# Reworked semaphore waits for slot and buffer reuse in the send, gather, table-store and segment-max passes of the graph network kernel

A Trainium2 kernel in raw Bass, reviewed for correctness before it was run.

## The reference

~~~python
import numpy as np
import jax
import jax.numpy as jnp
def _softmax(x, axis=-1):
    return jax.nn.softmax(x, axis=axis)
def _gelu(x):
    return jax.nn.gelu(x, approximate=True)
def _silu(x):
    return jax.nn.silu(x)
def _sigmoid(x):
    return jax.nn.sigmoid(x)
def _layernorm(x, axis=-1, eps=1e-05):
    m = jnp.mean(x, axis=axis, keepdims=True)
    v = jnp.var(x, axis=axis, keepdims=True)
    return (x - m) / jnp.sqrt(v + eps)
def _scatter_add(tgt, idx, src, axis=0):
    return tgt.at[idx].add(src)
def _segment_sum(src, seg, n):
    return jax.ops.segment_sum(src, seg, n)
kernel_name = 'mk_gnn_resnorm_d4_gnn_r32_dee1c2'
def setup_inputs(seed: int=0):
    np.random.seed(seed)
    _w = jnp.asarray
    def _rec_inputs():
        import jax
        import jax.numpy as jnp
        _gk = jax.random.key(seed)
        x = -0.0002117 + 1 * jax.random.normal(jax.random.fold_in(_gk, 1), (3125, 256), jnp.float32)
        _s = jax.random.randint(jax.random.fold_in(_gk, 2), (25000,), 0, 3125, jnp.int32)
        _d = jax.random.randint(jax.random.fold_in(_gk, 3), (25000,), 0, 3125, jnp.int32)
        _loop = jnp.arange(3125, dtype=jnp.int32)
        src = jnp.concatenate([_s, _d, _loop])
        dst = jnp.concatenate([_d, _s, _loop])
        _o = jnp.argsort(dst, stable=True)
        src = src[_o]
        dst = dst[_o]
        edge_attr_8 = -0.00019784 + 0.999804 * jax.random.normal(jax.random.fold_in(_gk, 12), (53125, 8), jnp.float32)
        edge_type_16 = jax.random.randint(jax.random.fold_in(_gk, 14), (53125,), 0, 16, jnp.int32)
        edge_weight = jax.random.uniform(jax.random.fold_in(_gk, 15), (53125,), jnp.float32, 0.0, 1)
        return (x, src, dst, edge_attr_8, edge_type_16, edge_weight)
    x, src, dst, edge_attr_8, edge_type_16, edge_weight = _rec_inputs()
    def _L0_gnn_setup():
        import jax, jax.numpy as jnp
        import numpy as np
        N_NODES = 3125
        N_EDGES = 100000
        D_IN = 256
        D_OUT = 256
        key = jax.random.key(seed)
        k1, k2, k3, k4, k5 = jax.random.split(key, 5)
        X = jax.random.normal(k1, (N_NODES, D_IN), dtype=jnp.float32)
        edge_row = jax.random.randint(k2, (N_EDGES,), 0, N_NODES, dtype=jnp.int32)
        edge_col = jax.random.randint(k3, (N_EDGES,), 0, N_NODES, dtype=jnp.int32)
        edge_val = jax.random.uniform(k4, (N_EDGES,), dtype=jnp.float32)
        W = jax.random.normal(k5, (D_OUT, D_IN), dtype=jnp.float32) * (6.0 / (D_IN + D_OUT)) ** 0.5
        b = jnp.zeros((D_OUT,), dtype=jnp.float32)
        return {'X': X, 'edge_row': edge_row, 'edge_col': edge_col, 'edge_val': edge_val, 'W': W, 'b': b}
    _L0_gnn_all = _L0_gnn_setup()
    _L0_gnn_in = {k: v for k, v in _L0_gnn_all.items() if k in ('W', 'b')}
    del _L0_gnn_all
    def _L1_gnn_setup():
        import jax, jax.numpy as jnp
        import numpy as np
        N = 3125
        E = 25000
        FEAT = 256
        HEADS = 8
        HEAD_DIM = FEAT // HEADS
        SCALING = HEAD_DIM ** (-0.5)
        key = jax.random.key(seed)
        ks = jax.random.split(key, 8)
        w_scale = (2.0 / (FEAT + FEAT)) ** 0.5
        return {'nfeat': jax.random.normal(ks[0], (N, FEAT), dtype=jnp.float32), 'attn_bias': jax.random.normal(ks[1], (E, HEADS), dtype=jnp.float32), 'Wq': jax.random.normal(ks[2], (FEAT, FEAT), dtype=jnp.float32) * w_scale, 'Wk': jax.random.normal(ks[3], (FEAT, FEAT), dtype=jnp.float32) * w_scale, 'Wv': jax.random.normal(ks[4], (FEAT, FEAT), dtype=jnp.float32) * w_scale, 'Wo': jax.random.normal(ks[5], (FEAT, FEAT), dtype=jnp.float32) * w_scale, 'src': jax.random.randint(ks[6], (E,), 0, N, dtype=jnp.int32), 'dst': jax.random.randint(ks[7], (E,), 0, N, dtype=jnp.int32)}
    _L1_gnn_all = _L1_gnn_setup()
    _L1_gnn_in = {k: v for k, v in _L1_gnn_all.items() if k in ('Wq', 'Wk', 'Wv', 'Wo')}
    del _L1_gnn_all
    def _L2_gnn_setup():
        import jax, jax.numpy as jnp
        import numpy as np
        N_NODES = 50000
        N_EDGES = 25000
        HDIM = 256
        NUMRELS = 16
        def _gru_cell(x, h, w_ih, w_hh, b_ih, b_hh):
            gi = x @ w_ih.T + b_ih
            gh = h @ w_hh.T + b_hh
            i_r, i_z, i_n = jnp.split(gi, 3, axis=-1)
            h_r, h_z, h_n = jnp.split(gh, 3, axis=-1)
            r = jax.nn.sigmoid(i_r + h_r)
            z = jax.nn.sigmoid(i_z + h_z)
            n = jnp.tanh(i_n + r * h_n)
            return (1.0 - z) * n + z * h
        key = jax.random.key(seed)
        ks = jax.random.split(key, 9)
        h = jax.random.normal(ks[0], (N_NODES, HDIM), dtype=jnp.float32)
        relvectors = jax.random.normal(ks[1], (NUMRELS, HDIM), dtype=jnp.float32)
        s = 1.0 / np.sqrt(HDIM)
        w_ih = jax.random.uniform(ks[2], (3 * HDIM, HDIM), minval=-s, maxval=s, dtype=jnp.float32)
        w_hh = jax.random.uniform(ks[3], (3 * HDIM, HDIM), minval=-s, maxval=s, dtype=jnp.float32)
        b_ih = jax.random.uniform(ks[4], (3 * HDIM,), minval=-s, maxval=s, dtype=jnp.float32)
        b_hh = jax.random.uniform(ks[5], (3 * HDIM,), minval=-s, maxval=s, dtype=jnp.float32)
        edge_src = jax.random.randint(ks[6], (N_EDGES,), 0, N_NODES, dtype=jnp.int32)
        edge_dst = jax.random.randint(ks[7], (N_EDGES,), 0, N_NODES, dtype=jnp.int32)
        edge_rel = jax.random.randint(ks[8], (N_EDGES,), 0, NUMRELS, dtype=jnp.int32)
        return {'h': h, 'relvectors': relvectors, 'w_ih': w_ih, 'w_hh': w_hh, 'b_ih': b_ih, 'b_hh': b_hh, 'edge_src': edge_src, 'edge_dst': edge_dst, 'edge_rel': edge_rel}
    _L2_gnn_all = _L2_gnn_setup()
    _L2_gnn_in = {k: v for k, v in _L2_gnn_all.items() if k in ('relvectors', 'w_ih', 'w_hh', 'b_ih', 'b_hh')}
    del _L2_gnn_all
    def _L3_gnn_setup():
        import jax, jax.numpy as jnp
        import numpy as np
        N_NODES = 50000
        def gcn_conv(x, src, dst, W, b):
            N = x.shape[0]
            h = x @ W
            ones = jnp.ones(dst.shape, dtype=h.dtype)
            deg = jax.ops.segment_sum(ones, dst, num_segments=N) + 1.0
            dinv = jax.lax.rsqrt(deg)
            norm = dinv[src] * dinv[dst]
            agg = jax.ops.segment_sum(h[src] * norm[:, None], dst, num_segments=N)
            agg = agg + h * (dinv * dinv)[:, None]
            return agg + b
        key = jax.random.key(seed)
        ks = jax.random.split(key, 8)
        in_dim, mid_dim, out_dim, fc_mid, proj_dim = (256, 128, 64, 128, 256)
        n_edges = 25000
        x = jax.random.normal(ks[0], (N_NODES, in_dim), dtype=jnp.float32)
        edge_index = jax.random.randint(ks[1], (2, n_edges), 0, N_NODES, dtype=jnp.int64)
        def glorot(k, fan_in, fan_out):
            lim = np.sqrt(6.0 / (fan_in + fan_out)).astype(np.float32)
            return jax.random.uniform(k, (fan_in, fan_out), jnp.float32, -lim, lim)
        return {'x': x, 'edge_index': edge_index, 'W1': glorot(ks[2], in_dim, mid_dim), 'b1': jnp.zeros((mid_dim,), jnp.float32), 'W2': glorot(ks[3], mid_dim, out_dim), 'b2': jnp.zeros((out_dim,), jnp.float32), 'fc1_w': glorot(ks[4], out_dim, fc_mid), 'fc1_b': jnp.zeros((fc_mid,), jnp.float32), 'fc2_w': glorot(ks[5], fc_mid, proj_dim), 'fc2_b': jnp.zeros((proj_dim,), jnp.float32)}
    _L3_gnn_all = _L3_gnn_setup()
    _L3_gnn_in = {k: v for k, v in _L3_gnn_all.items() if k in ('W1', 'b1', 'W2', 'b2', 'fc1_w', 'fc1_b', 'fc2_w', 'fc2_b')}
    del _L3_gnn_all
    return {'x': x, 'src': src, 'dst': dst, 'edge_attr_8': edge_attr_8, 'edge_type_16': edge_type_16, 'edge_weight': edge_weight, 'L0_gnn_W': _L0_gnn_in['W'], 'L0_gnn_b': _L0_gnn_in['b'], 'L1_gnn_Wq': _L1_gnn_in['Wq'], 'L1_gnn_Wk': _L1_gnn_in['Wk'], 'L1_gnn_Wv': _L1_gnn_in['Wv'], 'L1_gnn_Wo': _L1_gnn_in['Wo'], 'L2_gnn_relvectors': _L2_gnn_in['relvectors'], 'L2_gnn_w_ih': _L2_gnn_in['w_ih'], 'L2_gnn_w_hh': _L2_gnn_in['w_hh'], 'L2_gnn_b_ih': _L2_gnn_in['b_ih'], 'L2_gnn_b_hh': _L2_gnn_in['b_hh'], 'L3_gnn_W1': _L3_gnn_in['W1'], 'L3_gnn_b1': _L3_gnn_in['b1'], 'L3_gnn_W2': _L3_gnn_in['W2'], 'L3_gnn_b2': _L3_gnn_in['b2'], 'L3_gnn_fc1_w': _L3_gnn_in['fc1_w'], 'L3_gnn_fc1_b': _L3_gnn_in['fc1_b'], 'L3_gnn_fc2_w': _L3_gnn_in['fc2_w'], 'L3_gnn_fc2_b': _L3_gnn_in['fc2_b']}
def reference(x, src, dst, edge_attr_8, edge_type_16, edge_weight, L0_gnn_W, L0_gnn_b, L1_gnn_Wq, L1_gnn_Wk, L1_gnn_Wv, L1_gnn_Wo, L2_gnn_relvectors, L2_gnn_w_ih, L2_gnn_w_hh, L2_gnn_b_ih, L2_gnn_b_hh, L3_gnn_W1, L3_gnn_b1, L3_gnn_W2, L3_gnn_b2, L3_gnn_fc1_w, L3_gnn_fc1_b, L3_gnn_fc2_w, L3_gnn_fc2_b):
    import jax
    import jax.numpy as jnp
    def _L0_gnn_ref(X, edge_row, edge_col, edge_val, W, b):
        import jax, jax.numpy as jnp
        import numpy as np
        N_NODES = 3125
        N_EDGES = 100000
        D_IN = 256
        D_OUT = 256
        msgs = edge_val[:, None] * X[edge_col]
        h = jax.ops.segment_sum(msgs, edge_row, num_segments=N_NODES)
        return h @ W.T + b
    def _L1_gnn_ref(nfeat, attn_bias, Wq, Wk, Wv, Wo, src, dst):
        import jax, jax.numpy as jnp
        import numpy as np
        N = 3125
        E = 25000
        FEAT = 256
        HEADS = 8
        HEAD_DIM = FEAT // HEADS
        SCALING = HEAD_DIM ** (-0.5)
        n = nfeat.shape[0]
        q = (nfeat @ Wq.T).reshape(n, HEADS, HEAD_DIM) / SCALING
        k = (nfeat @ Wk.T).reshape(n, HEADS, HEAD_DIM)
        v = (nfeat @ Wv.T).reshape(n, HEADS, HEAD_DIM)
        attn = jnp.einsum('ehd,ehd->eh', k[src], q[dst])
        attn = attn + attn_bias
        m = jax.ops.segment_max(attn, dst, num_segments=n)
        a = jnp.exp(attn - m[dst])
        s = jax.ops.segment_sum(a, dst, num_segments=n)
        a = a / s[dst]
        out = jax.ops.segment_sum(v[src] * a[:, :, None], dst, num_segments=n)
        return out.reshape(n, FEAT) @ Wo.T
    def _L2_gnn_ref(h, relvectors, w_ih, w_hh, b_ih, b_hh, edge_src, edge_dst, edge_rel):
        import jax, jax.numpy as jnp
        import numpy as np
        N_NODES = 50000
        N_EDGES = 25000
        HDIM = 256
        NUMRELS = 16
        def _gru_cell(x, h, w_ih, w_hh, b_ih, b_hh):
            gi = x @ w_ih.T + b_ih
            gh = h @ w_hh.T + b_hh
            i_r, i_z, i_n = jnp.split(gi, 3, axis=-1)
            h_r, h_z, h_n = jnp.split(gh, 3, axis=-1)
            r = jax.nn.sigmoid(i_r + h_r)
            z = jax.nn.sigmoid(i_z + h_z)
            n = jnp.tanh(i_n + r * h_n)
            return (1.0 - z) * n + z * h
        msg = h[edge_src] + relvectors[edge_rel]
        red = jax.ops.segment_sum(msg, edge_dst, num_segments=h.shape[0])
        return _gru_cell(red, h, w_ih, w_hh, b_ih, b_hh)
    def _L3_gnn_ref(x, edge_index, W1, b1, W2, b2, fc1_w, fc1_b, fc2_w, fc2_b):
        import jax, jax.numpy as jnp
        import numpy as np
        N_NODES = 50000
        def gcn_conv(x, src, dst, W, b):
            N = x.shape[0]
            h = x @ W
            ones = jnp.ones(dst.shape, dtype=h.dtype)
            deg = jax.ops.segment_sum(ones, dst, num_segments=N) + 1.0
            dinv = jax.lax.rsqrt(deg)
            norm = dinv[src] * dinv[dst]
            agg = jax.ops.segment_sum(h[src] * norm[:, None], dst, num_segments=N)
            agg = agg + h * (dinv * dinv)[:, None]
            return agg + b
        src, dst = (edge_index[0], edge_index[1])
        h = jax.nn.relu(gcn_conv(x, src, dst, W1, b1))
        h = jax.nn.relu(gcn_conv(h, src, dst, W2, b2))
        h = h @ fc1_w + fc1_b
        h = h @ fc2_w + fc2_b
        return h
    edge_index = jnp.stack([src, dst])
    x = _layernorm(x + _L0_gnn_ref(x, src, dst, edge_weight, L0_gnn_W, L0_gnn_b), axis=-1)
    x = _layernorm(x + _L1_gnn_ref(x, edge_attr_8, L1_gnn_Wq, L1_gnn_Wk, L1_gnn_Wv, L1_gnn_Wo, src, dst), axis=-1)
    x = _layernorm(x + _L2_gnn_ref(x, L2_gnn_relvectors, L2_gnn_w_ih, L2_gnn_w_hh, L2_gnn_b_ih, L2_gnn_b_hh, src, dst, edge_type_16), axis=-1)
    x = _layernorm(x + _L3_gnn_ref(x, edge_index, L3_gnn_W1, L3_gnn_b1, L3_gnn_W2, L3_gnn_b2, L3_gnn_fc1_w, L3_gnn_fc1_b, L3_gnn_fc2_w, L3_gnn_fc2_b), axis=-1)
    return x
_drawn_inputs = setup_inputs
def setup_inputs(seed=0):
    import zlib
    import numpy as np
    out = dict(_drawn_inputs(seed))
    spreads = {'L0_gnn_b': (0.0, 0.1),
     'L3_gnn_b1': (0.0, 0.299),
     'L3_gnn_b2': (0.0, 0.1),
     'L3_gnn_fc1_b': (0.0, 0.1),
     'L3_gnn_fc2_b': (0.0, 0.1)}
    factors = {'L2_gnn_b_ih': 8.0, 'L2_gnn_b_hh': 8.0}
    for name, (base, spread) in spreads.items():
        noise = np.random.default_rng([zlib.crc32(name.encode()), seed]).standard_normal(out[name].shape)
        drawn = base * np.exp(spread * noise) if base else spread * noise
        out[name] = jnp.asarray(drawn.astype(out[name].dtype))
    for name, factor in factors.items():
        out[name] = (out[name] * factor).astype(out[name].dtype)
    return out
~~~

## The kernel before

This version passed the check below.

Parts that the change does not touch are left out, as marked.

~~~python
from contextlib import ExitStack
import concourse.bass as bass
from concourse import mybir
F32 = mybir.dt.float32
I32 = mybir.dt.int32
ALU = mybir.AluOpType
ACT = mybir.ActivationFunctionType
AX = mybir.AxisListType
P = 128
EPS = 1e-5
BIG = float(2**100)
RECW = 13
R_SRC, R_DST, R_TYPE, R_W, R_POS, R_BIAS = 0, 1, 2, 3, 4, 5
U = 8
PR = 4
GRP = 16
class Link:
    def __init__(self, eng, sem, done=0, turn=None, per_turn=0):
        self.eng, self.sem, self.done, self.turn, self.per_turn, self.n = eng, sem, done, turn, per_turn, 0
    def __call__(self, ins):
        self.n += 1
        ins.then_inc(self.sem, 1)
# ... lines 23 to 26 left out
def gnn_kernel(nc, x, src, dst, edge_attr, edge_type, edge_weight, w0, b0, wq, wk, wv, wo, rel,
               w_ih, w_hh, b_ih, b_hh, w1, b1, w2, b2, fc1_w, fc1_b, fc2_w, fc2_b, out, debug=None):
    N, D = x.shape
    E, H = edge_attr.shape
    NREL = rel.shape[0]
    D1, D2, DF = w1.shape[1], w2.shape[1], fc1_w.shape[1]
    DH = D // H
    NB = -(-N // P)
    NLAST = N - (NB - 1) * P
    EC = E // P
    EREST = E - EC * P
    T = -(-(-(-E // P) + NB - 1) // GRP) * GRP
    TURNS = T // U
    SCALE = float(DH) ** 0.5
    assert D == 256 and H * GRP == P and EREST < P
    tab_rec = nc.dram_tensor("tab_rec", (E + P, RECW), I32, kind="Internal").ap()
    MW = D + 1
    tab_m = nc.dram_tensor("tab_m", (E + P, MW), F32, kind="Internal").ap()
    tab_k = nc.dram_tensor("tab_k", (NB * P, D), F32, kind="Internal").ap()
    tab_v = nc.dram_tensor("tab_v", (NB * P, D), F32, kind="Internal").ap()
    tab_x = nc.dram_tensor("tab_x", (NB * P, D), F32, kind="Internal").ap()
    tab_h1 = nc.dram_tensor("tab_h1", (NB * P, D1), F32, kind="Internal").ap()
    tab_h2 = nc.dram_tensor("tab_h2", (NB * P, D2), F32, kind="Internal").ap()
    with ExitStack() as ctx:
        def sb(name, shape, dt=F32):
            return ctx.enter_context(nc.sbuf_tensor(name, shape, dt))
        def sem(name):
            return ctx.enter_context(nc.semaphore(name))
        X = sb("X", [P, NB * D])
        ACCW = 272
        acc = sb("acc", [P, NB * ACCW])
        Q = sb("Q", [P, NB * D])
        S = sb("S", [P, T * H])
# ... lines 60 to 63 left out
        NWT = 10 + 2 * (3 * D // P)
        WT = sb("WT", [P, 2, NWT * P])
# ... lines 66 to 69 left out
        REL = sb("REL", [NREL, D])
        BO = {}
# ... lines 72 to 78 left out
        G = sb("G", [P, U, D + 4])
# ... lines 80 to 106 left out
        A = sb("A", [P, D])
        AT = sb("AT", [P, 2, P])
        XS = sb("XS", [P, D])
        XT = sb("XT", [P, 2, P])
        Y = sb("Y", [P, D])
        KV = sb("KV", [P, 2 * D])
# ... lines 113 to 121 left out
        ms = sb("ms", [P, P])
        mrow = sb("mrow", [P, GRP, H + 1])
        padr = sb("padr", [P, RECW], I32)
        rest = acc[:, (EC + 1) * RECW:]
# ... lines 126 to 138 left out
        PS = [ctx.enter_context(nc.psum_tensor(f"PS{i}", [P, 512], F32)) for i in range(8)]
# ... lines 140 to 148 left out
        v_set, pe_set = s_("v_set"), s_("pe_set")
        tabs = s_("tabs")
        N_W = 5 * 1 + 2 + 5 + 7
        passed = sem("passed")
        block = ctx.enter_context(nc.Block())
        def rows(ap, n):
            return ap.rearrange("(a n) -> a n", a=1)
        class Pass:
            def __init__(self, name, table, width, weighted=False):
                self.name, self.table, self.w, self.weighted = name, table, width, weighted
                self.idx = sem(name + "_idx")
                self.rows = ROWS
                self.used = sem(name + "_used")
                self.oh = sem(name + "_oh") if name not in ("keys", "vals") else None
                self.added = sem(name + "_added")
        NORMS = ["n1", "n2", "n3", "n5"]
        ROWS = [sem(f"rows{u}") for u in range(U)]
        pm = Pass("send", tab_m, MW)
        p0 = Pass("take", tab_m, D)
        pk = Pass("keys", tab_k, D)
# ... lines 169 to 172 left out
        ORDER = [pm, pk, pv, p2, pc1, pc2]
        for n, p in enumerate(ORDER):
            p.base = 16 * TURNS * n
        p0.rows, p0.base = [sem(f"taken{u}") for u in range(U)], 0
        def settle(eng):
            eng.sem_inc(passed, 1)
        @block.gpsimd
        def _(pool):
# ... lines 181 to 183 left out
            pool.memset(ones[:, :], 1.0).then_inc(consts, 1)
            pool.iota(iota_i[:, :], [[1, 512]], base=0, channel_multiplier=0).then_inc(blank, 1)
            pool.wait_ge(blank, 4)
            pool.affine_select(out=ident[:, :], in_=ident[:, :], compare_op=ALU.not_equal, fill=1.0, base=0,
                               pattern=[[-1, P]], channel_multiplier=1).then_inc(consts, 1)
            pool.affine_select(out=tri[:, :], in_=tri[:, :], compare_op=ALU.is_ge, fill=0.0, base=0,
                               pattern=[[1, NB]], channel_multiplier=-1).then_inc(consts, 1)
            pool.tensor_copy(iota_f[:, :], iota_i[:, :]).then_inc(consts, 1)
            pool.wait_ge(blank, 4)
            pool.affine_select(out=triP[:, :], in_=triP[:, :], compare_op=ALU.is_gt, fill=0.0, base=0,
                               pattern=[[1, P]], channel_multiplier=-1).then_inc(consts, 1)
            with pool.Fori(0, TURNS) as i:
                for u in range(U):
                    if u % (U // 2) == 0:
                        pool.wait_ge(pm.idx, i * 2 + (u // (U // 2) + 1))
                    pool.wait_ge(pm.oh, i * U + (u + 1))
                    settle(pool)
                    pool.indirect_dma_start(tab_m[0:E, :], bass.IndirectOffsetOnAxis(ap=idx[:, u:u + 1], axis=0),
                                            G[:, u, :MW], None, bounds_check=E - 1, oob_is_err=False
                                            ).then_inc(pm.rows[u], 16)
            def gathers(p, ready, count):
                pool.wait_ge(ready, count)
                with pool.Fori(0, TURNS) as i:
                    for u in range(U):
                        if u % (U // 2) == 0:
                            pool.wait_ge(p.idx, i * 2 + (u // (U // 2) + 1))
                        pool.wait_ge(p.used, i * U + (u + 1))
                        settle(pool)
                        pool.indirect_dma_start(G[:, u, :p.w], None, p.table,
                                                bass.IndirectOffsetOnAxis(ap=idx[:, u:u + 1], axis=0)
                                                ).then_inc(p.rows[u], 16)
            gathers(pk, tabs, 16 * 2 * NB)
            gathers(pv, tabs, 16 * 2 * NB)
            gathers(p2, tabs, 16 * 3 * NB)
            gathers(pc1, tabs, 16 * 4 * NB)
            gathers(pc2, tabs, 16 * 5 * NB)
        @block.sync
        def _(sp):
# ... lines 222 to 225 left out
            sp.dma_start(X[0:NLAST, (NB - 1) * D:NB * D], x[nx:N, :]).then_inc(ld_x, 16)
            for to, of in ((in_dst, dst), (in_src, src), (in_typ, edge_type), (in_w, edge_weight)):
                sp.dma_start(to[:, 0:EC], of[0:EC * P].rearrange("(p t) -> p t", t=EC)).then_inc(ld_e, 16)
                sp.dma_start(to[0:EREST, EC:EC + 1],
                             of[EC * P:E].rearrange("(p t) -> p t", t=1)).then_inc(ld_e, 16)
            sp.dma_start(in_att[:, 0:EC * H], edge_attr[0:EC * P, :].rearrange("(p t) h -> p (t h)", t=EC)
                         ).then_inc(ld_e, 16)
            sp.dma_start(in_att[0:EREST, EC * H:(EC + 1) * H], edge_attr[EC * P:E, :]).then_inc(ld_e, 16)
            sp.wait_ge(recs_done, 2)
            sp.dma_start(tab_rec[0:EC * P, :].rearrange("(p t) c -> p t c", t=EC), recs[:, 0:EC, :]
                         ).then_inc(rec_out, 16)
            sp.dma_start(tab_rec[EC * P:E, :], recs[0:EREST, EC, :]).then_inc(rec_out, 16)
            sp.dma_start(tab_rec[E:E + P, :], padr[:, :]).then_inc(rec_out, 16)
            sp.wait_ge(s_("pad_m"), 1)
            sp.dma_start(tab_m[E:E + P, :], G[:, 0, 0:MW]).then_inc(rec_out, 16)
            sp.wait_ge(rec_out, 64)
            sp.wait_ge(v_set, 3)
            with sp.Fori(0, T) as t:
                first = sp.value_load(as_row[0][0:1, bass.ds(t, 1)], min_val=0, max_val=E)
                sp.dma_start(rec[:, bass.ds(t * RECW, RECW)], tab_rec[bass.ds(first, P), :]).then_inc(rec_in, 16)
            for u in range(U):
                sp.wait_ge(pm.rows[u], 16 * TURNS)
            with sp.Fori(0, TURNS) as i:
                for u in range(U):
                    first = sp.value_load(as_row[1][0:1, bass.ds(i * U + u, 1)], min_val=0, max_val=E)
                    sp.wait_ge(p0.used, i * U + (u + 1))
                    sp.dma_start(G[:, u, 0:MW], tab_m[bass.ds(first, P), :]).then_inc(p0.rows[u], 16)
            def store(ready, table, of):
                with sp.Fori(0, NB) as b:
                    sp.wait_ge(ready, b + 1)
                    for tb, o in zip(table, of):
                        sp.dma_start(tb[bass.ds(b * P, P), :], o).then_inc(tabs, 16)
            store(s_("n1_kv"), (tab_k, tab_v), (KV[:, 0:D], KV[:, D:2 * D]))
            store(s_("n2_x"), (tab_x,), (XS[:, :],))
            store(s_("n3_h"), (tab_h1,), (KV[:, 0:D1],))
            store(s_("n4_h"), (tab_h2,), (KV[:, 0:D2],))
            sp.wait_ge(s_("n5_done"), 1)
            sp.dma_start(out[0:nx, :].rearrange("(b p) n -> p b n", p=P),
                         X[:, 0:(NB - 1) * D].rearrange("p (b n) -> p b n", n=D)).then_inc(s_("out"), 16)
            sp.dma_start(out[nx:N, :], X[0:NLAST, (NB - 1) * D:NB * D]).then_inc(s_("out"), 16)
            sp.wait_ge(s_("out"), 32)
        WMATS = [(w0, D), (wq, D), (wk, D), (wv, D), (wo, D), (w_ih, 3 * D), (w_hh, 3 * D)]
        WCOL = {}
# ... lines 269 to 273 left out
        def _(act):
            r = 0
            for w, n in WMATS:
                act.dma_start(wnat[:, r:r + n // P, :], w.rearrange("(r p) n -> p r n", p=P)).then_inc(ld_w, 16)
                r += n // P
            act.dma_start(W1[:, :, :], w1.rearrange("(c p) n -> p c n", p=P)).then_inc(ld_w, 16)
            act.dma_start(W2[:, :], w2).then_inc(ld_w, 16)
            act.dma_start(FC1[:, :], fc1_w).then_inc(ld_w, 16)
            act.dma_start(FC2[:, :], fc2_w).then_inc(ld_w, 16)
            act.dma_start(REL[:, :], rel).then_inc(ld_w, 16)
            for n, b in (("b0", b0), ("ih", b_ih), ("hh", b_hh), ("fc1", fc1_b), ("fc2", fc2_b), ("b1", b1), ("b2", b2)):
                act.dma_start(brow[:, BO[n]:BO[n] + b.shape[0]], rows(b, b.shape[0])).then_inc(ld_w, 16)
            for r in range(NWT):
                act.wait_ge(wt_t, r + 1)
                act.copy(WT[:, :, r * P:(r + 1) * P],
                         PS[r % 4][:, 0:2 * P].rearrange("p (c n) -> p c n", c=2)).then_inc(wt_c, 1)
            act.wait_ge(wt_t, NWT + 1)
            act.copy(b12[:, :], PS[4][:, 0:D1 + D2]).then_inc(wt_c, 1)
            def window(p, i, h, field=R_SRC):
                n = U // 2
                for u in range(n * h, n * h + n):
                    act.wait_ge(p.rows[u], i * 16 + p.base)
                act.copy(idx[:, n * h:n * h + n],
                         rec[:, bass.ds(i * (U * RECW) + n * h * RECW, n * RECW)]
                         .rearrange("p (t c) -> p t c", c=RECW)[:, :, field]).then_inc(p.idx, 1)
            def windows(p):
                with act.Fori(0, TURNS) as i:
                    window(p, i, 0)
                    window(p, i, 1)
            def norm_std(l, name, b):
                act.wait_ge(s_("var"), b + (NORMS.index(name) * NB + 1))
                act.activation(mv[:, 2:3], mv[:, 1:2], ACT.Sqrt, bias=epsb[:, 0:1]).then_inc(s_("std"), 1)
            def turned(p, i, u, first):
                act.wait_ge(s_(p.name + "_ohT"), i * U + (u + 1))
                act.wait_ge(s_(p.name + "_sel"), i * U + (u + 1))
                act.copy(ohT[:, u % 2, :], PS[u % 2][:, 0:P]).then_inc(s_(p.name + "_ohTc"), 1)
            act.wait_ge(s_("places"), 1)
            with act.Fori(0, TURNS) as i:
                window(pm, i, 0, R_POS)
                window(pm, i, 1, R_POS)
                for u in range(U):
                    turned(pm, i, u, None)
            with act.Fori(0, NB) as b:
                act.wait_ge(s_("n1_free"), b + 1)
                act.copy(A[:, :], acc[:, bass.ds(b * ACCW, D)]).then_inc(s_("n1_a"), 1)
                act.wait_ge(s_("n1_aT"), b + 1)
                act.copy(AT[:, :, :], PS[0][:, 0:D].rearrange("p (c n) -> p c n", c=2)).then_inc(s_("n1_aTc"), 1)
                norm_std(None, "n1", b)
                act.wait_ge(s_("n1_xT"), b + 1)
                act.copy(XT[:, :, :], PS[2][:, 0:D].rearrange("p (c n) -> p c n", c=2)).then_inc(s_("n1_xTc"), 1)
                act.wait_ge(s_("n1_qkv"), b + 1)
                act.wait_ge(tabs, b * 32)
                act.mul(Q[:, bass.ds(b * D, D)], PS[3][:, 0:D], SCALE).then_inc(s_("n1_q"), 1)
                act.copy(KV[:, :], PS[4][:, 0:2 * D]).then_inc(s_("n1_kv"), 1)
            with act.Fori(0, TURNS) as i:
                window(pk, i, 0)
                window(pk, i, 1)
                for u in range(U):
                    turned(pk, i, u, None)
            with act.Fori(0, T // GRP) as g:
                act.wait_ge(s_("m_sg"), g + 1)
                act.copy(S[:, bass.ds(g * P, P)], sg[:, :]).then_inc(s_("m_s"), 1)
                act.wait_ge(s_("m_T"), g * 2 + 1)
                act.copy(sT[:, :], PS[0][:, 0:P]).then_inc(s_("m_Tc"), 1)
                act.copy(dT[:, 1:P + 1], PS[1][:, 0:P]).then_inc(s_("m_Tc"), 1)
                act.wait_ge(s_("m_T"), g * 2 + 2)
                act.copy(mrow[:, :, 0:H], PS[2][:, 0:P].rearrange("p (t h) -> p t h", h=H)).then_inc(s_("m_row"), 1)
                act.copy(mrow[:, :, H:H + 1], PS[3][:, 0:P].rearrange("p (t h) -> p t h", h=H)[:, :, 0:1]
                         ).then_inc(s_("m_row"), 1)
            with act.Fori(0, TURNS) as i:
                window(pv, i, 0)
                window(pv, i, 1)
                for u in range(U):
                    turned(pv, i, u, None)
                    act.wait_ge(s_("vals_d"), i * U + (u + 1))
# ... lines 349 to 384 left out
        def _(pe):
# ... lines 386 to 418 left out
            def sums(p, types=False):
                pe.sem_inc(p.used, U)
                with pe.Fori(0, TURNS) as i:
                    for u in range(U):
                        pe.wait_ge(p.oh, i * U + (u + 1))
                        pe.wait_ge(p.rows[u], i * 16 + (p.base + 16))
                        pe.wait_ge(p.added, i * U + (u + 1))
                        last = pe.matmul(PS[4 + u % PR][:, 0:p.w], oh[:, u % PR, :], G[:, u, :p.w],
                                         start=True, stop=True)
                        if types:
                            last = pe.matmul(PS[4 + u % PR][:, D:D + NREL], oh[:, u % PR, :], tyf[:, u % PR, :],
                                             start=True, stop=True)
                        last.then_inc(p.used, 1)
            def chosen(p, i, u):
                pe.wait_ge(s_(p.name + "_1h"), i * U + (u + 1))
# ... lines 434 to 436 left out
            pe.wait_ge(ld_x, 32)
            pe.sem_inc(s_("send_sel"), 2)
            with pe.Fori(0, TURNS) as i:
                for u in range(U):
                    tile = pe.value_load(bs_row[0][0:1, bass.ds(i * U + u, 1)], min_val=0, max_val=NB - 1)
                    chosen(pm, i, u)
                    pe.wait_ge(pm.added, i * U + (u + 1))
                    pe.matmul(PS[4 + u % PR][:, 0:D], ohT[:, u % 2, :], X[:, bass.ds(tile * D, D)],
                              start=True, stop=True).then_inc(s_("send_sel"), 1)
            sums(p0)
            with pe.Fori(0, NB) as b:
                pe.wait_ge(s_("n1_a"), b + 1)
                turn2(PS[0], A).then_inc(s_("n1_aT"), 1)
                pe.wait_ge(s_("n1_aTc"), b + 1)
                bias(PS[1][:, 0:D], "b0", D)
                times(PS[1][:, 0:D], AT, "w0", 0, D, False).then_inc(s_("n1_h"), 1)
                pe.wait_ge(s_("n1_ln"), b + 1)
                turn2(PS[2], XS).then_inc(s_("n1_xT"), 1)
                pe.wait_ge(s_("n1_xTc"), b + 1)
                times(PS[3][:, 0:D], XT, "wq", 0, D, True)
                times(PS[4][:, 0:D], XT, "wk", 0, D, True)
                times(PS[4][:, D:2 * D], XT, "wv", 0, D, True).then_inc(s_("n1_qkv"), 1)
            pe.wait_ge(s_("n1_kv"), NB)
            pe.sem_inc(s_("keys_sel"), 2)
            with pe.Fori(0, TURNS) as i:
                for u in range(U):
                    tile = pe.value_load(bs_row[0][0:1, bass.ds(i * U + u, 1)], min_val=0, max_val=NB - 1)
                    chosen(pk, i, u)
                    pe.wait_ge(pk.added, i * U + (u + 1))
                    pe.matmul(PS[4 + u % PR][:, 0:D], ohT[:, u % 2, :], Q[:, bass.ds(tile * D, D)],
                              start=True, stop=True).then_inc(s_("keys_sel"), 1)
            with pe.Fori(0, T // GRP) as g:
                pe.wait_ge(s_("m_sg"), g + 1)
                pe.wait_ge(s_("m_dg"), g + 1)
                pe.transpose(PS[0][:, 0:P], sg[:, :], ident[:, :])
                pe.transpose(PS[1][:, 0:P], dg[:, :], ident[:, :]).then_inc(s_("m_T"), 1)
                pe.wait_ge(s_("m_ms"), g + 1)
                pe.transpose(PS[2][:, 0:P], ms[:, :], ident[:, :])
                pe.transpose(PS[3][:, 0:P], la[:, :], ident[:, :]).then_inc(s_("m_T"), 1)
                pe.wait_ge(s_("m_row"), g * 2 + 2)
                for u in range(GRP):
                    pe.wait_ge(s_("m_oh"), g * GRP + (u + 1))
                    pe.wait_ge(s_("m_added"), g * GRP + (u + 1))
                    pe.matmul(PS[4 + u % PR][:, 0:H + 1], oh[:, u % PR, :], mrow[:, u, :],
                              start=True, stop=True).then_inc(s_("m_mm"), 1)
            pe.sem_inc(s_("vals_sel"), 2)
            pe.sem_inc(pv.used, U)
            with pe.Fori(0, TURNS) as i:
                for u in range(U):
                    tile = pe.value_load(bs_row[0][0:1, bass.ds(i * U + u, 1)], min_val=0, max_val=NB - 1)
                    chosen(pv, i, u)
                    pe.matmul(PS[2 + u % 2][:, 0:H], ohT[:, u % 2, :], mx[:, bass.ds(tile * H, H)],
# ... lines 489 to 491 left out
                    pe.matmul(PS[4 + u % PR][:, 0:D + H], oh[:, u % PR, :], work[:, u % 2, :],
                              start=True, stop=True).then_inc(pv.used, 1)
            with pe.Fori(0, NB) as b:
                pe.wait_ge(s_("n2_a"), b + 1)
# ... lines 496 to 542 left out
        def _(dve):
            lk = s_("v_link")
            link = Link(dve, lk)
            NOEDGE = 1 << 20
# ... lines 547 to 564 left out
            for k, field in ((0, in_dst), (1, in_src)):
# ... lines 566 to 568 left out
                for b in range(NB):
                    link(dve.tensor_scalar(junk, tile_of, float(b), None, ALU.is_equal, ALU.add,
                                           accum_out=cntn[k][:, b:b + 1]))
                dve.sem_inc(s_("v_cnt"), 1)
            link(dve.memset(G[:, 0, :], float(NOEDGE)))
            dve.sem_inc(s_("pad_m"), 1)
            for k in range(2):
                dve.wait_ge(pe_set, 3 * k + 1)
# ... lines 577 to 591 left out
                link(dve.tensor_scalar((dstl, offs)[k][:, :], PS[4][:, 0:T], float(NB - 1), -float(P),
                                       ALU.min, ALU.mult))
            dve.sem_inc(v_set, 2)
            dve.wait_ge(pe_set, 7)
            link(dve.tensor_copy(cnt[:, :], PS[5][:, 0:NB]))
# ... lines 597 to 616 left out
            link(dve.tensor_tensor(rec3[:, :, R_POS], rec3[:, :, R_POS], small_t[:, :], ALU.add))
            dve.sem_inc(s_("places"), 1)
            done = link.n
            def onehot(p, i, u, t, ready, used, used_at, weighted=False):
                dve.wait_ge(used, used_at)
                dve.tensor_scalar(oh[:, u % PR, :], iota_f[:, 0:P], dstl[:, bass.ds(t, 1)],
                                  recf[:, bass.ds(t * RECW + R_W, 1)] if weighted else None,
                                  ALU.is_equal, *([ALU.mult] if weighted else [])).then_inc(ready, 1)
            def add_up(p, i, u, w, k=0):
                tile = dve.value_load(bs_row[k][0:1, bass.ds(i * U + u, 1)], min_val=0, max_val=NB - 1)
                to = acc[:, bass.ds(tile * ACCW, w)]
                dve.wait_ge(p.used, i * U + (u + 1 + U))
                dve.wait_ge(p.added, i * U + (u + PR))
                dve.tensor_tensor(to, to, PS[4 + u % PR][:, 0:w], ALU.add).then_inc(p.added, 1)
            LAG = 2
            def sums(p, types=False):
                dve.sem_inc(p.added, PR)
                with dve.Fori(0, TURNS) as i:
                    for u in range(U + LAG):
                        if u < U:
                            if types:
                                dve.wait_ge(p.used, i * U + (u + 1 + U - PR))
                                dve.tensor_scalar(tyf[:, u % PR, :], iota_f[:, 0:NREL],
                                                  recf[:, bass.ds(i * (U * RECW) + (u * RECW + R_TYPE), 1)], None,
                                                  ALU.is_equal).then_inc(s_("types"), 1)
                                dve.wait_ge(s_("types"), i * U + (u + 1))
                            onehot(p, i, u, i * U + u, p.oh, p.used, i * U + (u + 1 + U - PR), p.weighted)
                        if u >= LAG:
                            add_up(p, i, u - LAG, p.w + (NREL if types else 0))
            def norm(name, b, lkn, to):
                lkn(dve.bn_stats(stats[:, 0:6], Y[:, :]))
                settle(dve)
                dve.bn_aggr(mv[:, 0:2], stats[:, 0:6]).then_inc(s_("var"), 1)
                dve.wait_ge(s_("std"), b + (NORMS.index(name) * NB + 1))
                lkn(dve.reciprocal(mv[:, 3:4], mv[:, 2:3]))
                return dve.tensor_scalar(to, Y[:, :], mv[:, 0:1], mv[:, 3:4], ALU.subtract, ALU.mult)
            dve.sem_inc(pm.added, PR)
            dve.sem_inc(s_("v_sent"), 1)
            with dve.Fori(0, TURNS) as i:
                for u in range(U + LAG):
                    if u < U:
                        onehot(pm, i, u, i * U + u, s_("send_1h"), s_("send_sel"), i * U + (u + 1))
                    if u >= LAG:
                        v = u - LAG
                        dve.wait_ge(pm.rows[v], i * 16)
                        dve.wait_ge(s_("send_sel"), i * U + (v + 3))
                        dve.tensor_scalar(G[:, v, 0:D], PS[4 + v % PR][:, 0:D],
                                          recf[:, bass.ds(i * (U * RECW) + (v * RECW + R_W), 1)], None, ALU.mult
                                          ).then_inc(pm.added, 1)
                        dve.wait_ge(pm.added, i * U + (v + 1 + PR))
                        dve.tensor_scalar(G[:, v, D:MW], rec[:, bass.ds(i * (U * RECW) + (v * RECW + R_SRC), 1)],
                                          1.0, None, ALU.mult).then_inc(pm.oh, 1)
            dve.wait_ge(pm.oh, T)
            dve.sem_inc(p0.added, PR)
            with dve.Fori(0, TURNS) as i:
                for u in range(U + LAG):
                    if u < U:
                        dve.wait_ge(p0.rows[u], i * 16 + (p0.base + 16))
                        dve.wait_ge(p0.used, i * U + (u + 1 + U - PR))
                        dve.tensor_scalar(oh[:, u % PR, :], iota_f[:, 0:P], G[:, u, D:MW],
                                          offs[:, bass.ds(i * U + u, 1)], ALU.subtract, ALU.is_equal
                                          ).then_inc(p0.oh, 1)
                    if u >= LAG:
                        add_up(p0, i, u - LAG, D, 1)
            dve.wait_ge(ld_x, 32)
            dve.wait_ge(p0.added, T + PR)
            dve.sem_inc(s_("n1_free"), 1)
            k1 = s_("n1_link")
            with dve.Fori(0, NB) as b:
# ... lines 686 to 688 left out
                ln(norm("n1", b, ln, XS[:, :]))
                dve.sem_inc(s_("n1_ln"), 1)
                settle(dve)
                ln(dve.tensor_copy(X[:, bass.ds(b * D, D)], XS[:, :]))
                dve.wait_ge(s_("n1_qkv"), b + 1)
                dve.sem_inc(s_("n1_free"), 1)
                ln.end()
            link2 = Link(dve, lk, done)
            link2(dve.memset(acc[:, :], 0.0))
            dve.sem_inc(pk.added, PR)
            dve.sem_inc(pk.used, U)
            kk = s_("keys_link")
            with dve.Fori(0, TURNS) as i:
                for u in range(U + LAG):
                    if u < U:
                        onehot(pk, i, u, i * U + u, s_("keys_1h"), s_("keys_sel"), i * U + (u + 1 + 2 - 2))
                    if u >= LAG:
                        v = u - LAG
                        dve.wait_ge(s_("keys_sel"), i * U + (v + 3))
                        dve.wait_ge(pk.rows[v], i * 16 + (pk.base + 16))
                        dve.tensor_tensor(prod[:, v % 2, :], G[:, v, 0:D], PS[4 + v % PR][:, 0:D], ALU.mult
                                          ).then_inc(kk, 1)
                        dve.wait_ge(kk, i * (2 * U) + (2 * v + 1))
                        dve.tensor_reduce(S[:, bass.ds((i * U + v) * H, H)],
                                          prod[:, v % 2, :].rearrange("p (h d) -> p h d", h=H), AX.X, ALU.add
                                          ).then_inc(kk, 1)
                        dve.wait_ge(kk, i * (2 * U) + (2 * v + 2))
                        dve.sem_inc(pk.added, 1)
                        dve.sem_inc(pk.used, 1)
            dve.sem_inc(s_("m_added"), PR)
            dve.sem_inc(s_("m_mm0"), 1)
            km = s_("m_link")
            with dve.Fori(0, T // GRP) as g:
                ln = Link(dve, km, 0, g, 7)
                dve.wait_ge(s_("m_T"), g * 2)
                dve.wait_ge(s_("m_s"), g)
                settle(dve)
                ln(dve.tensor_copy(dg[:, :].rearrange("p (t h) -> p t h", h=H),
                                   recf[:, bass.ds(g * (GRP * RECW), GRP * RECW)]
                                   .rearrange("p (t c) -> p t c", c=RECW)[:, :, R_DST:R_DST + 1]
                                   .to_broadcast([P, GRP, H])))
                dve.sem_inc(s_("m_dg"), 1)
                ln(dve.tensor_tensor(sg[:, :].rearrange("p (t h) -> p t h", h=H),
                                     S[:, bass.ds(g * P, P)].rearrange("p (t h) -> p t h", h=H),
                                     recf[:, bass.ds(g * (GRP * RECW), GRP * RECW)]
                                     .rearrange("p (t c) -> p t c", c=RECW)[:, :, R_BIAS:], ALU.add))
                dve.sem_inc(s_("m_sg"), 1)
                dve.wait_ge(s_("m_Tc"), g * 2 + 2)
                ln(dve.tensor_tensor(fl[:, :], dT[:, 1:P + 1], dT[:, 0:P], ALU.not_equal))
                ln(dve.tensor_scalar(fl[:, :], fl[:, :], -BIG, None, ALU.mult))
                ln(dve.tensor_tensor(la[:, :], dT[:, 1:P + 1], dT[:, 2:P + 2], ALU.not_equal))
                ln(dve.tensor_tensor_scan(ms[:, :], fl[:, :], sT[:, :], -BIG, ALU.add, ALU.max))
                ln(dve.tensor_tensor(ms[:, :], ms[:, :], la[:, :], ALU.mult))
                dve.sem_inc(s_("m_ms"), 1)
                ln.end()
                for u in range(GRP + LAG):
                    if u < GRP:
                        dve.wait_ge(s_("m_mm"), g * GRP + max(u + 1 - PR, 0))
                        dve.tensor_scalar(oh[:, u % PR, :], iota_f[:, 0:P], dstl[:, bass.ds(g * GRP + u, 1)], None,
                                          ALU.is_equal).then_inc(s_("m_oh"), 1)
                    if u >= LAG:
                        v = u - LAG
                        tile = dve.value_load(bs_row[0][0:1, bass.ds(g * GRP + v, 1)], min_val=0, max_val=NB - 1)
                        to = mx[:, bass.ds(tile * H, H)]
                        dve.wait_ge(s_("m_mm"), g * GRP + (v + 1))
                        dve.tensor_scalar(mv[:, 0:1], PS[4 + v % PR][:, H:H + 1], BIG, -BIG, ALU.mult, ALU.add
                                          ).then_inc(s_("m_off"), 1)
                        dve.wait_ge(s_("m_off"), g * GRP + (v + 1))
                        dve.scalar_tensor_tensor(to, PS[4 + v % PR][:, 0:H], mv[:, 0:1], to, ALU.add, ALU.max
                                                 ).then_inc(s_("m_added"), 1)
                        dve.wait_ge(s_("m_added"), g * GRP + (v + 1 + PR))
            dve.sem_inc(pv.added, PR)
            with dve.Fori(0, TURNS) as i:
                for u in range(U):
                    t = i * U + u
                    onehot(pv, i, u, t, s_("vals_1h"), pv.used, i * U + (u + 1 + U - PR))
                    dve.wait_ge(s_("vals_sel"), i * U + (u + 3))
                    dve.wait_ge(pv.used, i * U + (u + 1 + U - 2))
                    dve.tensor_tensor(work[:, u % 2, D:D + H], S[:, bass.ds(t * H, H)], PS[2 + u % 2][:, 0:H],
                                      ALU.subtract).then_inc(s_("vals_d"), 1)
                    dve.wait_ge(s_("vals_e"), i * U + (u + 1))
                    dve.wait_ge(pv.rows[u], i * 16 + (pv.base + 16))
                    dve.tensor_tensor(work[:, u % 2, 0:D].rearrange("p (h d) -> p h d", h=H),
                                      G[:, u, 0:D].rearrange("p (h d) -> p h d", h=H),
                                      work[:, u % 2, D:D + H, None].to_broadcast([P, H, DH]), ALU.mult
# ... lines 774 to 776 left out
            with dve.Fori(0, NB) as b:
                ln = Link(dve, s_("n2_link"), 0, b, 6)
                ln(dve.tensor_scalar(small[:, 0:H], acc[:, bass.ds(b * ACCW + D, H)], 1e-30, None, ALU.max))
                ln(dve.reciprocal(small[:, 8:8 + H], small[:, 0:H]))
                dve.tensor_tensor(A[:, :].rearrange("p (h d) -> p h d", h=H),
# ... lines 782 to 785 left out
                ln(dve.tensor_tensor(Y[:, :], X[:, bass.ds(b * D, D)], PS[1][:, 0:D], ALU.add))
                dve.wait_ge(tabs, b * 16 + 16 * 2 * NB)
                norm("n2", b, ln, XS[:, :]).then_inc(s_("n2_x"), 1)
                dve.wait_ge(s_("n2_x"), b + 1)
# ... lines 790 to 799 left out
            link2(dve.reciprocal(dinv[:, :], dinv[:, :]))
            dve.wait_ge(tabs, 16 * 3 * NB)
            with dve.Fori(0, NB) as b:
                ln = Link(dve, s_("n3_link"), 0, b, 9)
# ... lines 804 to 823 left out
                dve.wait_ge(s_("n3_h1"), b + 1)
                dve.wait_ge(tabs, b * 16 + 16 * 3 * NB)
                dve.tensor_scalar(KV[:, 0:D1], PS[1][:, 0:D1], dinv[:, bass.ds(b, 1)], None, ALU.mult
                                  ).then_inc(s_("n3_h"), 1)
# ... lines 828 to 834 left out
            def gcn(name, b, ln, w, boff, last_sem, at):
                ln(dve.tensor_tensor(A[:, 0:w], acc[:, bass.ds(b * ACCW, w)], Q[:, bass.ds(b * D, w)], ALU.add))
                ln(dve.scalar_tensor_tensor(A[:, 0:w], A[:, 0:w], dinv[:, bass.ds(b, 1)],
                                            b12[:, boff:boff + w], ALU.mult, ALU.add))
                dve.tensor_scalar(A[:, 0:w], A[:, 0:w], 0.0, None, ALU.max).then_inc(s_(name + "_a"), 1)
            dve.wait_ge(tabs, 16 * 4 * NB)
            dve.wait_ge(s_("n3_hs"), NB)
            with dve.Fori(0, NB) as b:
                ln = Link(dve, s_("n4_link"), 0, b, 2)
                gcn("n4", b, ln, D1, 0, None, None)
                dve.wait_ge(s_("n4_h2"), b + 1)
                dve.wait_ge(tabs, b * 16 + 16 * 4 * NB)
                dve.tensor_scalar(KV[:, 0:D2], PS[1][:, 0:D2], dinv[:, bass.ds(b, 1)], None, ALU.mult
                                  ).then_inc(s_("n4_h"), 1)
# ... lines 849 to 854 left out
            dve.wait_ge(pc2.added, T + PR)
            dve.wait_ge(tabs, 16 * 5 * NB)
            dve.wait_ge(s_("n4_hs"), NB)
            with dve.Fori(0, NB) as b:
# ... lines 859 to 863 left out
                ln.end()
            dve.sem_inc(s_("n5_done"), 1)
_INS = ['x', 'src', 'dst', 'edge_attr_8', 'edge_type_16', 'edge_weight', 'L0_gnn_W', 'L0_gnn_b', 'L1_gnn_Wq',
        'L1_gnn_Wk', 'L1_gnn_Wv', 'L1_gnn_Wo', 'L2_gnn_relvectors', 'L2_gnn_w_ih', 'L2_gnn_w_hh', 'L2_gnn_b_ih',
        'L2_gnn_b_hh', 'L3_gnn_W1', 'L3_gnn_b1', 'L3_gnn_W2', 'L3_gnn_b2', 'L3_gnn_fc1_w', 'L3_gnn_fc1_b',
        'L3_gnn_fc2_w', 'L3_gnn_fc2_b']
def kernel(**inputs):
# ... lines 871 to 876 left out
    for name in _INS:
        a = _np.ascontiguousarray(inputs[name])
        arrays[f"in_{name}_dram"] = a
        args.append(nc.dram_tensor(f"in_{name}_dram", a.shape, _mybir.dt.from_np(a.dtype), kind="ExternalInput").ap())
    out = nc.dram_tensor("out_0_dram", tuple(inputs['x'].shape), _mybir.dt.float32, kind="ExternalOutput").ap()
# ... lines 882 to 885 left out
~~~

## The change

The change replaces waits whose threshold is zero on the first trip with waits on credit counters that start at the number of free slots. The sync engine now turns finished sends into `pm.used` credits, the scalar engine refills `idx` against `p.used`, and the segment-max loop counts `m_mm` from `PR`. The wait for the K/V store moves to the end of its trip, and waits in the segment-max loop that other waits already imply are dropped, together with two increments.

~~~diff
--- before.py
+++ after.py
@@ -242,10 +242,13 @@
             sp.wait_ge(v_set, 3)
             with sp.Fori(0, T) as t:
                 first = sp.value_load(as_row[0][0:1, bass.ds(t, 1)], min_val=0, max_val=E)
                 sp.dma_start(rec[:, bass.ds(t * RECW, RECW)], tab_rec[bass.ds(first, P), :]).then_inc(rec_in, 16)
-            for u in range(U):
-                sp.wait_ge(pm.rows[u], 16 * TURNS)
+            sp.sem_inc(pm.used, U)
+            with sp.Fori(0, TURNS) as i:
+                for u in range(U):
+                    sp.wait_ge(pm.rows[u], i * 16 + 16)
+                    sp.sem_inc(pm.used, 1)
             with sp.Fori(0, TURNS) as i:
                 for u in range(U):
                     first = sp.value_load(as_row[1][0:1, bass.ds(i * U + u, 1)], min_val=0, max_val=E)
                     sp.wait_ge(p0.used, i * U + (u + 1))
@@ -290,10 +293,9 @@
             act.wait_ge(wt_t, NWT + 1)
             act.copy(b12[:, :], PS[4][:, 0:D1 + D2]).then_inc(wt_c, 1)
             def window(p, i, h, field=R_SRC):
                 n = U // 2
-                for u in range(n * h, n * h + n):
-                    act.wait_ge(p.rows[u], i * 16 + p.base)
+                act.wait_ge(p.used, i * U + (n * h + n))
                 act.copy(idx[:, n * h:n * h + n],
                          rec[:, bass.ds(i * (U * RECW) + n * h * RECW, n * RECW)]
                          .rearrange("p (t c) -> p t c", c=RECW)[:, :, field]).then_inc(p.idx, 1)
             def windows(p):
@@ -321,11 +323,11 @@
                 norm_std(None, "n1", b)
                 act.wait_ge(s_("n1_xT"), b + 1)
                 act.copy(XT[:, :, :], PS[2][:, 0:D].rearrange("p (c n) -> p c n", c=2)).then_inc(s_("n1_xTc"), 1)
                 act.wait_ge(s_("n1_qkv"), b + 1)
-                act.wait_ge(tabs, b * 32)
                 act.mul(Q[:, bass.ds(b * D, D)], PS[3][:, 0:D], SCALE).then_inc(s_("n1_q"), 1)
                 act.copy(KV[:, :], PS[4][:, 0:2 * D]).then_inc(s_("n1_kv"), 1)
+                act.wait_ge(tabs, b * 32 + 32)
             with act.Fori(0, TURNS) as i:
                 window(pk, i, 0)
                 window(pk, i, 1)
                 for u in range(U):
@@ -464,8 +466,9 @@
                     chosen(pk, i, u)
                     pe.wait_ge(pk.added, i * U + (u + 1))
                     pe.matmul(PS[4 + u % PR][:, 0:D], ohT[:, u % 2, :], Q[:, bass.ds(tile * D, D)],
                               start=True, stop=True).then_inc(s_("keys_sel"), 1)
+            pe.sem_inc(s_("m_mm"), PR)
             with pe.Fori(0, T // GRP) as g:
                 pe.wait_ge(s_("m_sg"), g + 1)
                 pe.wait_ge(s_("m_dg"), g + 1)
                 pe.transpose(PS[0][:, 0:P], sg[:, :], ident[:, :])
@@ -650,16 +653,15 @@
                 dve.wait_ge(s_("std"), b + (NORMS.index(name) * NB + 1))
                 lkn(dve.reciprocal(mv[:, 3:4], mv[:, 2:3]))
                 return dve.tensor_scalar(to, Y[:, :], mv[:, 0:1], mv[:, 3:4], ALU.subtract, ALU.mult)
             dve.sem_inc(pm.added, PR)
-            dve.sem_inc(s_("v_sent"), 1)
             with dve.Fori(0, TURNS) as i:
                 for u in range(U + LAG):
                     if u < U:
                         onehot(pm, i, u, i * U + u, s_("send_1h"), s_("send_sel"), i * U + (u + 1))
                     if u >= LAG:
                         v = u - LAG
-                        dve.wait_ge(pm.rows[v], i * 16)
+                        dve.wait_ge(pm.used, i * U + (v + 1))
                         dve.wait_ge(s_("send_sel"), i * U + (v + 3))
                         dve.tensor_scalar(G[:, v, 0:D], PS[4 + v % PR][:, 0:D],
                                           recf[:, bass.ds(i * (U * RECW) + (v * RECW + R_W), 1)], None, ALU.mult
                                           ).then_inc(pm.added, 1)
@@ -715,14 +717,11 @@
                         dve.wait_ge(kk, i * (2 * U) + (2 * v + 2))
                         dve.sem_inc(pk.added, 1)
                         dve.sem_inc(pk.used, 1)
             dve.sem_inc(s_("m_added"), PR)
-            dve.sem_inc(s_("m_mm0"), 1)
             km = s_("m_link")
             with dve.Fori(0, T // GRP) as g:
                 ln = Link(dve, km, 0, g, 7)
-                dve.wait_ge(s_("m_T"), g * 2)
-                dve.wait_ge(s_("m_s"), g)
                 settle(dve)
                 ln(dve.tensor_copy(dg[:, :].rearrange("p (t h) -> p t h", h=H),
                                    recf[:, bass.ds(g * (GRP * RECW), GRP * RECW)]
                                    .rearrange("p (t c) -> p t c", c=RECW)[:, :, R_DST:R_DST + 1]
@@ -742,16 +741,16 @@
                 dve.sem_inc(s_("m_ms"), 1)
                 ln.end()
                 for u in range(GRP + LAG):
                     if u < GRP:
-                        dve.wait_ge(s_("m_mm"), g * GRP + max(u + 1 - PR, 0))
+                        dve.wait_ge(s_("m_mm"), g * GRP + (u + 1))
                         dve.tensor_scalar(oh[:, u % PR, :], iota_f[:, 0:P], dstl[:, bass.ds(g * GRP + u, 1)], None,
                                           ALU.is_equal).then_inc(s_("m_oh"), 1)
                     if u >= LAG:
                         v = u - LAG
                         tile = dve.value_load(bs_row[0][0:1, bass.ds(g * GRP + v, 1)], min_val=0, max_val=NB - 1)
                         to = mx[:, bass.ds(tile * H, H)]
-                        dve.wait_ge(s_("m_mm"), g * GRP + (v + 1))
+                        dve.wait_ge(s_("m_mm"), g * GRP + (v + 1 + PR))
                         dve.tensor_scalar(mv[:, 0:1], PS[4 + v % PR][:, H:H + 1], BIG, -BIG, ALU.mult, ALU.add
                                           ).then_inc(s_("m_off"), 1)
                         dve.wait_ge(s_("m_off"), g * GRP + (v + 1))
                         dve.scalar_tensor_tensor(to, PS[4 + v % PR][:, 0:H], mv[:, 0:1], to, ALU.add, ALU.max
~~~

## The check

The check is the build for the chip, then a run in the instruction-level simulator with its race detector on. The run must end, and the outputs must be finite and agree with the reference within bounds. The ways it can end:

A. it passes
B. a data race: two accesses to the same memory (SBUF, PSUM or DRAM) that nothing orders, a PSUM bank conflict among them
C. a semaphore race: a wait that different increments can meet, or an increment or clear that is not ordered with a wait and can change what the wait sees
D. deadlock or hang: instructions wait on each other for ever, whether the build finds the cycle, the simulator stops, or the run times out
E. NaN or inf turns up in an output or on the way
F. wrong values: finite, but they differ from the reference by more than the check allows
G. a read of memory that was never written or still holds another tile's data, or an access out of bounds
H. the build refuses the kernel: no space, an operand or instruction that the hardware rules do not allow, or a check of the builder such as low-precision accumulation
I. the chip stops the program with an error

## The review, before the run

E = 53125 and NB = 25, so T = 448, TURNS = 56, U = 8, PR = 4, GRP = 16.

**`pm.used`.** Only the sync engine increments it: 8 first, then 1 after each `sp.wait_ge(pm.rows[u], i * 16 + 16)`, in slot order.
- The vector engine waits for `i * U + (v + 1)`. That means (i-1)*8 + v + 1 sends have finished, so the previous send from `G[:, v]` is done.
- `window` waits for `i * U + (n * h + n)`. That means the previous turn's sends up to the last slot of this half are done, so those `idx` columns are free.
- On turn 0 the first 8 credits cover both waits.
- The last sync trip waits for 55*16+16 = 16*TURNS on every slot. `tab_m` is therefore complete before the p0 loads, as before.
- No cycle: the sends of turn i-1 need only turn i-1 work from the scalar, tensor and vector engines.
- The next DMA on `rows[u]` needs `pm.oh`, which follows the sync engine's wait, so increments on `rows[u]` do not overlap.

**`window` in the other passes.**
- pk: the vector engine increments `pk.used` after its own `pk.rows` wait and the `kk` wait.
- p2, pc1, pc2: the matmul that increments `p.used` follows `pe.wait_ge(p.rows[u], ...)`.
- pv: the matmul reads `work`, which is written after the `pv.rows` wait.
- In each case `p.used` therefore implies that the gather which read `idx` has finished.
- Across the pm-to-pk boundary, the sync engine waits for every pm row, then issues the p0 loads. The vector engine waits for those before `dve.sem_inc(pk.used, U)`.
- For pv, `pe.sem_inc(pv.used, U)` follows the segment-max loop, so all keys are consumed.
- The vector loops drain their `LAG` inside each turn, so waiting for consumption instead of landing closes no cycle.

**`tabs`.** `act.wait_ge(tabs, b * 32 + 32)` follows the `n1_kv` increment that lets the sync engine issue both stores of block b. The threshold equals all the increments issued so far, so both stores must land before `KV` is rewritten. The sync engine needs nothing later from the scalar engine.

**`m_mm`.** It starts at 4.
- `g * GRP + (u + 1)` means g*16 + u - 3 matmuls, so the previous reader of `oh[:, u % PR]` is done. For u = 0 that is matmul 12 of the previous group.
- `g * GRP + (v + 1 + PR)` means matmul v is done.
- `pe.sem_inc(s_("m_mm"), PR)` comes after the keys loop, which does not depend on the segment-max loop. The vector engine reaches its first wait with that credit on its way.

**Removed `m_T` and `m_s` waits: the place deserving the least trust.** `dg` and `sg` are rewritten in trip g with no wait at the top.
- Trip g-1 ends with a wait that covers matmul 15 of its group. Those matmuls follow all four transposes on the tensor engine, so the reads of `sg`, `dg`, `ms` and `la` are over.
- The scalar engine's read of `sg` in `act.copy(S[:, bass.ds(g * P, P)], sg[:, :])` precedes its `m_Tc` and `m_row` copies in the same FIFO. The vector engine waits for `m_Tc` at `g * 2 + 2`, and the matmuls wait for both `m_row` increments.
- This uses a later scalar instruction's completion for an earlier one. The shown code already does that: `pe.wait_ge(s_("n1_kv"), NB)` guards `Q`, which was written by the preceding `act.mul`. The Trainium skill's PSUM page says the ScalarE queue is strict FIFO and that increments fire on completion.
- The last group's `S` copy was not covered by the old `m_s` wait either.

**Dropped increments.** `v_sent` and `m_mm0` have no waiter in the shown code. A waiter in an omitted part would hang, which is a small remaining risk.

**Safe.** Shapes, operands, PSUM banks and arithmetic are untouched. No new memory is read. Each changed counter is incremented by one engine only, or by ordered DMAs.

Chances: A 0.89, B 0.04, C 0.02, D 0.03, E 0.002, F 0.008, G 0.003, H 0.005, I 0.002.

Forecast: A

## The result

The version passed the check.

## Which parts matter

Each of these was run through the same check:

- the change without its part at lines 246 to 247 (from `for u in range(U):`) of the kernel before: deadlocked ("DeadlockException: Deadlock detected! / simulate(): machine quiescent with 5 timeline(s) still parked — deadlock: /   core 0 I-1441: parked on SemWait { wait: SyncWait { sync_type: semaphore, id: 166, ant_name: Some("send_ohTc"), wait_mode: sem_ge_reg, wait_value: None, wait_reg: Some("PE_tmp_1436") }, receive_overhead_ns: 12 }")
- the change without its part at lines 294 to 328 (from `for u in range(n * h, n * h + n):`) of the kernel before: passed the check
- the change without its part at lines 746 to 753 (from `dve.wait_ge(s_("m_mm"), g * GRP + max(u + 1 - PR, 0))`) of the kernel before: failed with a data race ("PsumBankConflict: PSUM bank conflict (core 0): PE WRITE(PS4) and the earlier DVE READ(PS4) both use PSUM bank 4, partitions 0-31, and nothing orders them: the earlier instruction is DVE instruction #3953 and engine PE is only synchronized with DVE instructions through #3950. Two engines may not access one 2048-byte PSUM bank within the same 32-partition quadrant at the same time, reads included and whether or not their bytes overlap (here partitions 0-127 on DVE and 0-127 on PE): the bank is one single-ported RAM per partition and the hardware does not a")

## Why

The version passed with the race detector on. The runs with a part left out show whether three of its parts are needed. The numbers are T = 448, TURNS = 56, U = 8, PR = 4 and GRP = 16.

**`pm.used`.** The sync engine is the only producer shown. It gives 8 credits by `sp.sem_inc(pm.used, U)`, then one after each `sp.wait_ge(pm.rows[u], i * 16 + 16)`. The vector engine's `dve.wait_ge(pm.used, i * U + (v + 1))` therefore means that the previous send from `G[:, v]` has landed. The scalar engine's `act.wait_ge(p.used, i * U + (n * h + n))` means the same for the `idx` columns of that half.

The run without the sync engine's part deadlocked, because nothing then raises `pm.used`. The code order gives the chain:
- On the scalar engine, `window(pm, i, 0, R_POS)` stands before `turned(pm, i, u, None)`. On the first trip it waits for `pm.used` to reach 4, so the copy that increments `send_ohTc` is never reached.
- The tool shows a wait on `send_ohTc` parked, with a register named for PE. The tensor engine is thus held by the scalar engine.
- On the vector engine, the one-hot for u = 2 stands before the first wait on `pm.used`. It needs `send_sel` at 3, while the tensor engine's opening credit is 2.
- The pool waits for `pm.idx`, and the sync engine stays at its old wait for 16 * TURNS = 896.

That makes five engines, as the message counts. Only one of the five is printed, so the other four are read from the code.

**`m_mm`.** `pe.sem_inc(s_("m_mm"), PR)` starts the counter at 4. The wait `g * GRP + (u + 1)` then asks for g*16 + u - 3 matmuls, which frees `oh[:, u % PR, :]`. The wait `g * GRP + (v + 1 + PR)` asks for matmul v itself.

With the credit kept and the two old waits put back, the run failed with a PSUM bank conflict on PS4. The old `g * GRP + (v + 1)` is met four matmuls early, so the vector engine may read a bank that the tensor engine has not yet written for that step. The message does not name the trip. The opposite slip, new waits without the credit, was not run. By the code it would hang: the first one-hot would need a matmul that itself needs `m_oh`.

**`window` and `tabs`.** The run that kept the old scalar-engine lines, 294 to 328, also passed. Waiting on `p.rows` directly and waiting for `tabs` at `b * 32` before the write are therefore also good enough. The new forms hold as well. After the opening eight, each `p.used` credit follows a wait on that slot's send or gather, and `act.wait_ge(tabs, b * 32 + 32)` equals all increments that stores through that trip can make.

**The dropped `m_T` and `m_s` waits.** Before `dg` and `sg` are rewritten, the vector engine has waited in the previous trip for matmul 15 of that group. On the tensor engine those matmuls stand after all four transposes. The scalar copy out of `sg` stands before the `m_Tc` copies, which the vector engine also awaits. The full version passed, so the detector accepted this order. A run that changes only this part is not shown.

**Not settled.** Each half of the run over lines 294 to 328 was not run alone. Removing `v_sent` and `m_mm0` was not run separately either, but the pass shows that nothing needed them.

## On a chip

The rewrite of `sg` now relies on the scalar engine having finished an earlier read by the time its later `m_Tc` increments fire. The Trainium skill, page "PSUM — Partial Sum Buffer", says the ScalarE queue is strict FIFO and that increments attached to engine instructions fire on completion, which supports this; no chip run is shown.

## The review in hindsight

The review forecast a pass and was right. The deciding steps were the counts: `pm.used` from 8, where "On turn 0 the first 8 credits cover both waits", and `m_mm` from 4, where "`g * GRP + (v + 1 + PR)` means matmul v is done". The runs with a part left out show that the kernel breaks without the `pm.used` producer or without the two new `m_mm` thresholds.

It placed least trust in the dropped `m_T` and `m_s` waits and closed that with in-order completion. The pass agrees with it. Its remaining worry, a hidden waiter on `v_sent` or `m_mm0`, did not come true.

One sentence is loose: "Each changed counter is incremented by one engine only, or by ordered DMAs." The two stores of one block into `tab_k` and `tab_v` are not ordered with each other. What makes `tabs` safe is the threshold that equals every increment issued so far, which the review states in its `tabs` paragraph.

## What to carry to other kernels

When a semaphore is given a starting credit, every wait on it must be recounted: waits for a free slot absorb the credit where it equals the number of slots they free, and waits for a finished result must add it. Here keeping the credit but leaving the two old thresholds gave a PSUM bank conflict. When a wait moves to another counter, find the engine that raises it and check that it can do so before the waiter needs it; without that producer all five engines stopped.
